# A change to a kernel

A Trainium2 kernel in raw Bass. Each change is traced through the code before it is run; then its result is given, and at the end why.

## The inputs

The reference program's inputs, by name, type and shape:

~~~text
x: float32 [32, 128, 256]
ctx_1024: float32 [32, 128, 256]
mask_BxSxS2_ff1: float32 [32, 128, 128]
L0_xattn_Wq: float32 [256, 256]
L0_xattn_bq: float32 [256]
L0_xattn_Wk: float32 [256, 256]
L0_xattn_bk: float32 [256]
L0_xattn_Wv: float32 [256, 256]
L0_xattn_bv: float32 [256]
L0_ffn_w1: float32 [1024, 256]
L0_ffn_b1: float32 [1024]
L0_ffn_w2: float32 [256, 1024]
L0_ffn_b2: float32 [256]
L1_xattn_Wq: float32 [256, 256]
L1_xattn_bq: float32 [256]
L1_xattn_Wk: float32 [256, 256]
L1_xattn_bk: float32 [256]
L1_xattn_Wv: float32 [256, 256]
L1_xattn_bv: float32 [256]
L1_xattn_Wo: float32 [256, 256]
L1_xattn_bo: float32 [256]
L1_ffn_router_w: float32 [8, 256]
L1_ffn_router_b: float32 [8]
L1_ffn_experts_inter: float32 [8, 256, 1024]
L1_ffn_experts_out: float32 [8, 1024, 256]
~~~

## The kernel

This version passes the check below. Parts that the changes do not touch are left out, as marked.

~~~python
from contextlib import ExitStack
import concourse.bass as bass
from concourse import mybir
F32 = mybir.dt.float32
F32R = mybir.dt.float32r
BF16 = mybir.dt.bfloat16
I32 = mybir.dt.int32
ALU = mybir.AluOpType
ACT = mybir.ActivationFunctionType
AX = mybir.AxisListType
P = 128
D = 256
KC = D // P
NH = 16
HD = D // NH
NI = 1024
IC = NI // P
NE = 8
B = 32
GB = 4
NG = B // GB
GT = GB * P
UH = 8
NU = GB * NH // UH
NT = 6
SR = NT * HD
EPS = 1e-5
MASKED = 10000.0
# ... lines 29 to 34 stand in the diff
WQ, WK, WV, WO = (0, 3), (1, 4), (2, 5), 6
def build(nc, x, ctxT, mask, wT, bq, bk, bv, bo, w1, w1T, b1, w2T, b2, rwT, rb, e1, e2, out):
# ... lines 37 to 44 left out
    with ctx:
        def sb(name, shape, dt=F32):
            return ctx.enter_context(nc.sbuf_tensor(name, shape, dt))
        def sem(name):
            return ctx.enter_context(nc.semaphore(name))
        w_hi = sb("w_hi", [P, 7, KC, D], F32R)
        w_lo = sb("w_lo", [P, 7, KC, D], F32R)
# ... lines 52 to 57 left out
        bv_sb = sb("bv_sb", [P, 2, D])
# ... lines 59 to 67 left out
        ones = sb("ones", [P, P])
        half = sb("half", [P, GB])
# ... lines 70 to 75 stand in the diff
        stats = sb("stats", [P, GB, 6])
        mv = sb("mv", [P, GB, 2])
# ... lines 78 to 81 left out
        xm_hi = sb("xm_hi", [P, KC, GT], F32R)
        xm_lo = sb("xm_lo", [P, KC, GT], F32R)
        c_raw = sb("c_raw", [P, KC, GT])
        c_hi = sb("c_hi", [P, KC, GT], F32R)
        c_lo = sb("c_lo", [P, KC, GT], F32R)
        pf = sb("pf", [P, KC, GT])
        parts = sb("parts", [P, 3, KC, GT], BF16)
        v_sb = sb("v_sb", [P, 2, GB, NH, HD + 1])
# ... lines 90 to 105 left out
        h_hi = sb("h_hi", [P, 3, GT], F32R)
        h_lo = sb("h_lo", [P, 3, GT], F32R)
        ew_raw = sb("ew_raw", [P, RING, 2 * D])
        ew_hi = sb("ew_hi", [P, RING, 2 * D], F32R)
        ew_lo = sb("ew_lo", [P, RING, 2 * D], F32R)
# ... lines 111 to 119 left out
        ps = ctx.enter_context(nc.psum_tensor("ps", [P, 8, 512], F32))
# ... lines 121 to 123 left out
        s_wload = [sem("s_wload_a"), sem("s_wload_b")]
# ... lines 125 to 127 left out
        s_whi = sem("s_weights_hi")
# ... lines 129 to 136 left out
        s_chi = sem("s_ctx_hi")
        s_clo = sem("s_ctx_lo")
        s_kvmm = sem("s_kv_products")
        s_vev = sem("s_v_evacuated")
        s_qmm = sem("s_q_products")
        s_pev = sem("s_projection_evacuated")
        s_ph = sem("s_part0")
# ... lines 144 to 146 left out
        s_scr = sem("s_parts_in_dram")
# ... lines 148 to 163 left out
        s_exp = sem("s_exp")
        s_pv = sem("s_pv")
# ... lines 166 to 184 left out
        s_fy = sem("s_ffn_scaled")
# ... lines 186 to 191 left out
        s_x3 = sem("s_x3")
# ... lines 193 to 199 left out
        s_ewhi = sem("s_expert_chunk_hi")
        s_ewlo = sem("s_expert_chunk_lo")
        s_m1 = sem("s_moe_up")
        s_mhhi = sem("s_moe_h_hi")
        s_mhlo = sem("s_moe_h_lo")
        s_m2 = sem("s_moe_down")
# ... lines 206 to 231 left out
        def count(value):
            return max(value, 0) if isinstance(value, int) else value
        def ln_index(stage, g):
            if stage == 3:
# ... lines 236 to 245 stand in the diff
            return 4 * g + 3 if isinstance(g, int) and g == NG - 1 else 4 * g + 4
        def ln_stats(dve, src, t):
# ... lines 248 to 276 left out
        def ln_scalar(act, t, hi):
            for c in range(KC):
                act.wait_ge(s_xtmm, KC * t + c + 1)
                act.activation(hi[:, c, :], ps[:, 6 + c, :], ACT.Copy).then_inc(s_xhi, 1)
        def split_products(pe, dst, l_hi, l_lo, r_hi, r_lo, n):
            terms = [(l, r) for c in range(n) for l, r in ((l_hi, r_hi), (l_hi, r_lo), (l_lo, r_hi))
                     for l, r in ((l(c), r(c)),)]
            for k, (l, r) in enumerate(terms):
                mm = pe.matmul(dst, l, r, start=(k == 0), stop=(k == len(terms) - 1))
            return mm
# ... lines 287 to 311 stand in the diff
            act.activation(c_hi[:], c_raw[:], ACT.Copy).then_inc(s_chi, 1)
# ... lines 313 to 326 stand in the diff
            for n in range(KC):
# ... lines 328 to 331 left out
                act.activation(pf[:, n, :], ps[:, n, :], ACT.Identity,
                               bias=bq_sb[:, l, n:n + 1], scale=QK_SCALE).then_inc(s_pev, 1)
        def q_tensor(pe, l, g, t):
            for c in range(KC):
                pe.wait_ge(s_xhi, KC * t + c + 1)
                for n in range(KC):
                    for w in (w_hi, w_lo):
                        pe.matmul(ps[:, n, :], w[:, WQ[l], c, n * P:(n + 1) * P], xT_hi[:, c, :],
                                  start=(c == 0 and w is w_hi), stop=False)
            pe.wait_ge(s_xlo, KC * t + KC)
            for n in range(KC):
                for c in range(KC):
# ... lines 344 to 353 stand in the diff
        def rest_pool(pool, p):
            pool.wait_ge(s_ph, p + 1)
            pool.tensor_tensor(pf[:], pf[:], parts[:, 0], ALU.subtract).then_inc(s_pr, 1)
        def part2_pool(pool, p):
            pool.wait_ge(s_pm, p + 1)
            pool.tensor_tensor(parts[:, 2], pf[:], parts[:, 1], ALU.subtract).then_inc(s_pl, 1)
        def v_vector(dve, l, g, batches):
            v = 2 * g + l
            for b in batches:
                dve.wait_ge(s_kvmm, 6 * v + KC + b + 1)
# ... lines 364 to 372 stand in the diff
        def stack_load(sp, dst, scr, part_of, s, p, v, halves=(0, 1)):
            for hf_ in halves:
                if hf_ == 0:
                    sp.wait_ge(s_scr, 16 * (p + 1))
                cols = slice(hf_ * GT // 2, (hf_ + 1) * GT // 2)
                sp.wait_ge(s_stmm, count(NU * (v - 1) + NU // 2 * (hf_ + 1)))
                for j, part in enumerate(part_of):
                    sp.dma_start(dst[j * HD:(j + 1) * HD, :, cols],
                                 scr[part].rearrange("(h d) n -> d h n", d=HD)[:, :, cols]).then_inc(s[hf_], 16)
        def max_scores(pe, v, b, u, masked):
# ... lines 383 to 386 left out
            rows = slice(b * P, (b + 1) * P)
# ... lines 388 to 429 left out
        def transposed_out(pe, v, b):
            pe.wait_ge(s_pvc, GB * v + b + 1)
            pe.wait_ge(s_mtc, GB * v + min(b + 1 + AHEAD // 2, GB))
            pe.wait_ge(s_att, GB * v + b)
            for n in range(4):
                mm = pe.transpose(ps[:, 7, n * P:(n + 1) * P], pvs[:, b % 2, n * P:(n + 1) * P], ident[:])
            mm.then_inc(s_otmm, 1)
        def attention_products(pe, l, g, masked):
# ... lines 438 to 440 left out
            def scores_for_max(n):
                max_scores(pe, v, n // 2, n % 2, masked)
            def transposed_max(b):
                pe.wait_ge(s_mpk, GB * v + b + 1)
                pe.wait_ge(s_mtc, GB * v + b)
                if b == 0 and l == 0:
                    pe.wait_ge(s_wolo, KC * g)
                if b > AHEAD // 2:
                    pe.wait_ge(s_att, GB * v + b - AHEAD // 2)
                pe.transpose(ps_bf[0:2 * NH, 0:P], mpack[:, b % 2, :], identb[:]).then_inc(s_mtmm, 1)
            def shifted_scores(n):
                b, u = divmod(n, 2)
                j = NU * v + n
# ... lines 454 to 462 stand in the diff
                for k in range(UH):
# ... lines 464 to 471 left out
            def product_with_values(n):
                b, u = divmod(n, 2)
                pe.wait_ge(s_exp, NU * v + n + 1)
                if u == 0:
                    pe.wait_ge(s_pvc, GB * v + b)
                for k in range(UH):
                    h = UH * u + k
                    q = 32 * (h % 4)
# ... lines 480 to 490 stand in the diff
                    scores_for_max(n + AHEAD)
                if n + 1 < NU:
# ... lines 493 to 498 left out
        def attention_vector(dve, l, g, column=None):
            v = 2 * g + l
            def row_max(n):
                b, u = divmod(n, 2)
                for a in range(2):
                    dve.wait_ge(s_smm, 2 * (NU * v + n) + a + 1)
                    dve.tensor_reduce(mneg[:, b % 2, u * UH + 4 * a:u * UH + 4 * (a + 1)],
                                      ps[:, a, :].rearrange("p (h k) -> p h k", k=P),
                                      AX.X, ALU.max, negate=True).then_inc(s_max, 1)
                if u == 1:
                    dve.wait_ge(s_max, 2 * (NU * v + n + 1))
                    dve.wait_ge(s_mtmm, count(GB * v + b - 1))
                    dve.tensor_copy(mpack[:, b % 2, 0:NH], mneg[:, b % 2]).then_inc(s_mhi, 1)
                    dve.wait_ge(s_mhi, GB * v + b + 1)
                    dve.tensor_tensor(mpack[:, b % 2, NH:2 * NH], mneg[:, b % 2],
                                      mpack[:, b % 2, 0:NH], ALU.subtract).then_inc(s_mpk, 1)
            def normalise(b):
                dve.wait_ge(s_otmm, GB * v + b + 1)
                o = ps[:, 7, :].rearrange("p (h d) -> p h d", d=32)
                dve.reciprocal(rsum[:, b % 2, :], o[:, :, HD]).then_inc(s_rs, 1)
# ... lines 519 to 523 left out
                        dve.wait_ge(s_x1, GB * (g + 1))
# ... lines 525 to 534 stand in the diff
                if n % 2 == 0 and n > 0:
                    normalise(n // 2 - 1)
            normalise(GB - 1)
        def attention_scalar(act, l, g):
            v = 2 * g + l
            def max_copy(b):
                act.wait_ge(s_mtmm, GB * v + b + 1)
                act.wait_ge(s_mrow[b % 2], 32 * (2 * v + b // 2))
                act.activation(mrow[:, b % 2, :], ps_bf[0:2 * NH, 0:P], ACT.Copy).then_inc(s_mtc, 1)
            def exponential(n):
                j = NU * v + n
                act.wait_ge(s_stmm, j + 1)
                act.wait_ge(s_pv, count(j - 1))
                u = n % 2
                act.activation(prob[:, u, :], ps[:, 2 + 2 * u:4 + 2 * u, :], ACT.Exp).then_inc(s_exp, 1)
            def out_copy(b):
# ... lines 551 to 562 stand in the diff
                        max_copy((n + AHEAD) // 2)
        def attention_sync(sp, l, g):
            v = 2 * g + l
            for b in range(GB):
                sp.wait_ge(s_mtc, GB * v + b + 1)
# ... lines 568 to 576 stand in the diff
            dve.wait_ge(s_mask, 16 * (g + 1))
            dve.wait_ge(s_mflmm, g)
            dve.tensor_scalar(mdiff[:], mask_raw[:], 1.0, 0.0, ALU.not_equal, ALU.add,
                              accum_out=mcnt[:]).then_inc(s_mcnt, 1)
# ... lines 581 to 601 left out
        def ffn_tensor(pe, g, t):
# ... lines 603 to 607 left out
            def up(i):
                pe.wait_ge(s_gelu, IC * g + i - 1)
                up_part(i, xT_hi)
                up_part(i, xT_lo).then_inc(s_f1, 1)
            def down(i):
                for m, s in ((h_hi, s_fhi), (h_lo, s_flo)):
                    pe.wait_ge(s, IC * g + i + 1)
                    for b in range(GB):
                        mm = pe.matmul(ps[:, 2 + b // 2, (b % 2) * D:(b % 2 + 1) * D],
                                       m[:, i % 3, b * P:(b + 1) * P], sign2[:, i, :],
                                       start=(i == 0 and m is h_hi and b % 2 == 0),
                                       stop=(i == IC - 1 and m is h_lo), skip_group_check=True)
                mm.then_inc(s_f2, 1)
# ... lines 621 to 630 left out
        def ffn_scalar(act, g):
            for i in range(IC):
                act.wait_ge(s_f1, IC * g + i + 1)
                act.wait_ge(s_flo, count(IC * g + i - 1))
                if i == 0:
# ... lines 636 to 645 stand in the diff
                dve.wait_ge(s_fhi, n + 1)
                dve.tensor_tensor(h_lo[:, i % 3, :], hf[:, i % 2, :], h_hi[:, i % 3, :].bitcast(F32),
                                  ALU.subtract).then_inc(s_flo, 1)
# ... lines 649 to 651 left out
            for n in range(2):
                dve.tensor_tensor(y[:, 2 * n:2 * n + 2, :], ps[:, 2 + n, :].rearrange("p (b d) -> p b d", d=D),
                                  alpha2[:].unsqueeze(1).broadcast_to([P, 2, D]), ALU.mult).then_inc(s_fy, 1)
            for n in range(2):
                dve.wait_ge(s_fy, 2 * g + n + 1)
# ... lines 657 to 702 left out
        def router_tensor(pe, t):
            pe.wait_ge(s_xhi, KC * t + KC)
            pe.wait_ge(s_xlo, KC * t + KC)
            for b in range(GB):
                rows = slice(b * P, (b + 1) * P)
# ... lines 708 to 743 left out
        def expert_sync(sp, e, chunks):
            for i in chunks:
                n = IC * e + i
                r = i % RING
                if i >= RING:
                    sp.wait_ge(s_ewlo, n - RING + 1)
                sp.dma_start(ew_raw[:, r, 0:D].rearrange("p (c n) -> p c n", n=P), e1_c[e, i]).then_inc(s_ew[r], 16)
                sp.dma_start(ew_raw[:, r, D:2 * D], e2_c[e, i]).then_inc(s_ew[r], 16)
        def expert_split_scalar(act, e, i):
            n = IC * e + i
            r = i % RING
            act.wait_ge(s_ew[r], 32 * (2 * e + i // RING + 1))
            if i >= RING:
                act.wait_ge(s_m2, n - RING + 1)
            act.activation(ew_hi[:, r, :], ew_raw[:, r, :], ACT.Copy).then_inc(s_ewhi, 1)
        def expert_pool(pool, e, chunks):
            for i in chunks:
# ... lines 761 to 812 stand in the diff
                dve.scalar_tensor_tensor(out=acc[:, b], in0=ps[:, 4 + b // 2, (b % 2) * D:(b % 2 + 1) * D],
                                         scalar=column(b), in1=acc[:, b], op0=ALU.mult,
                                         op1=ALU.add).then_inc(s_macc, 1)
# ... lines 816 to 953 left out
        def _(sp):
# ... lines 955 to 959 left out
            for n in range(3):
                sp.dma_start(prob[:].rearrange("p u n -> p (u n)")[:, n * 2 * D:(n + 1) * 2 * D]
                             .rearrange("p (c d) -> p c d", d=D),
                             wT[4 + n].rearrange("(c p) d -> p c d", p=P)).then_inc(s_wload[1], 16)
            sp.dma_start(mask_raw[:], mask_g[0]).then_inc(s_mask, 16)
            sp.wait_ge(s_wlo, 1)
            sp.dma_start(ew_raw[:].rearrange("p r (a n) -> p (r a n)", a=1).rearrange("p (c n) -> p c n", c=KC),
                         w1T.rearrange("(c p) n -> p c n", p=P)).then_inc(s_wload[0], 16)
# ... lines 968 to 976 stand in the diff
                scratch_store(sp, q_scr[l], query_split(l, g))
            def load_k(l, g, halves=(0, 1)):
                stack_load(sp, ks, k_scr[l], K_PART, s_ks, key_split(l, g), 2 * g + l, halves)
            def load_q(l, g, halves=(0, 1)):
# ... lines 981 to 1007 stand in the diff
                        load_k(0, g + 1, (hf_,))
# ... lines 1009 to 1014 stand in the diff
            with sp.Fori(1, NG - 1) as g:
                body(g, False)
            body(NG - 1, True)
            expert_sync(sp, NG - 1, range(IC))
            general(sp, general_sync)
            sp.wait_ge(s_macc, GB * NE)
            sp.dma_start(out_g[0], acc[:]).then_inc(s_first, 16)
            sp.wait_ge(s_first, 16)
            sp.wait_ge(s_out, 16 * NG)
        @block.gpsimd
        def _(pool):
# ... lines 1026 to 1052 left out
            part2_pool(pool, 1)
            mask_pool(pool, 0)
            def store(g):
# ... lines 1056 to 1070 stand in the diff
                    part2_pool(pool, key_split(0, g + 1))
                bo_pool(pool, g, ln_index(2, g))
                if not last:
                    ln_pool(pool, ln_index(0, g + 1))
                rest_pool(pool, query_split(1, g))
                part2_pool(pool, query_split(1, g))
# ... lines 1077 to 1084 stand in the diff
            pool.wait_ge(s_x3, 2)
            pool.dma_start(acc[:], xr[:]).then_inc(s_out, 16)
            ln_pool(pool, ln_index(3, 0))
# ... lines 1088 to 1095 left out
        def _(act):
            act.wait_ge(s_small, SMALL)
            act.wait_ge(s_wload[0], 64)
            raw_a = ew_raw[:].rearrange("p r (c d) -> p r c d", d=D)
            raw_b = prob[:].rearrange("p u n -> p (u n)")
            act.activation(w_hi[:, 0:4], raw_a, ACT.Copy).then_inc(s_whi, 1)
            ctx_scalar(act, 0)
# ... lines 1103 to 1139 stand in the diff
            ln_scalar(act, ln_index(3, 0), xm_hi)
            router_scalar(act)
            with act.Fori(1, NG - 1) as g:
# ... lines 1143 to 1150 stand in the diff
            dve.memset(ps[:, 6, :], 0.0).then_inc(s_zero, 1)
            dve.memset(ks[SR:SR + 2, :, :], 1.0).then_inc(s_zero, 1)
# ... lines 1153 to 1156 left out
            dve.wait_ge(s_whi, 1)
            dve.tensor_tensor(w_lo[:, 0:4], raw_a, w_hi[:, 0:4].bitcast(F32), ALU.subtract).then_inc(s_wlo, 1)
            dve.wait_ge(s_whi, 2)
            dve.tensor_tensor(w_lo[:, 4:7].rearrange("p a c d -> p (a c d)"), raw_b[:, 0:6 * D],
                              w_hi[:, 4:7].rearrange("p a c d -> p (a c d)").bitcast(F32),
# ... lines 1162 to 1173 stand in the diff
            dve.tensor_reduce(alpha1[:], raw_b.rearrange("p (i d) -> p i d", d=D), AX.X, ALU.add,
                              apply_absolute_value=True).then_inc(s_alpha, 1)
            dve.wait_ge(s_alpha, 1)
            dve.tensor_scalar(alpha1[:], alpha1[:], 1.0 / D, None, ALU.mult).then_inc(s_alpha, 1)
            dve.wait_ge(s_whi, 5)
            dve.tensor_tensor(rw_lo[:], rw_raw[:], rw_hi[:].bitcast(F32), ALU.subtract).then_inc(s_wlo, 1)
            dve.wait_ge(s_a2mm, 1)
            dve.tensor_scalar(alpha2[:], ps[:, 5, 0:D], 1.0 / NI, None, ALU.mult).then_inc(s_alpha, 1)
# ... lines 1182 to 1207 stand in the diff
                    ln = ln_index(0, g + 1)
# ... lines 1209 to 1225 stand in the diff
                wo_vector(dve, g)
            body(0, False, None)
            dve.wait_ge(s_x3, 2)
# ... lines 1229 to 1232 left out
            dve.wait_ge(s_route, 1)
            dve.wait_ge(s_out, 16)
# ... lines 1235 to 1241 stand in the diff
        def _(pe):
            pe.wait_ge(s_const, CONSTS)
# ... lines 1244 to 1248 left out
            pe.wait_ge(s_vev, GB)
# ... lines 1250 to 1257 left out
            pe.wait_ge(s_pev, 2 * KC)
            pe.wait_ge(s_xlo, KC)
# ... lines 1260 to 1270 stand in the diff
                    kv_tensor(pe, 0, g + 1)
                ln_tensor(pe, ln_index(2, g))
                if not last:
                    pe.wait_ge(s_vev, GB * (2 * g + 3))
                q_tensor(pe, 1, g, ln_index(2, g))
                if not last:
# ... lines 1277 to 1288 stand in the diff
                if not last:
# ... lines 1290 to 1295 left out
            pe.wait_ge(s_max, 2 * NU * 2)
            router_tensor(pe, ln_index(3, 0))
            router_count_tensor(pe)
            pe.wait_ge(s_carry, 1)
# ... lines 1300 to 1307 stand in the diff
CONSTS = 9
# ... lines 1309 to 1342 left out
~~~

## The check

Each version is built for the chip and then run in the instruction-level simulator with its race detector on. The run must end, and the outputs must be finite and agree with the reference within bounds. A version can fail by a data race, a semaphore race, a deadlock, NaN or inf, wrong values, a read of memory that it has not written, or a refusal by the build. The simulator fills memory that was never written with NaN and refuses most reads of bytes that still belong to an earlier tile.

## Change 1, to the kernel above

~~~diff
--- before.py
+++ after.py
@@ -29,6 +29,7 @@
 CAPACITY = B * P // NE
 RING = 4
 AHEAD = 6
+EARLY = 3
 QK_SCALE = float(HD) ** -0.5
 Q_PART = (0, 0, 1, 1, 0, 2)
 K_PART = (0, 1, 0, 1, 2, 0)
@@ -70,6 +71,7 @@
         eps = sb("eps", [P, GB])
         far = sb("far", [P, GB])
         carrier = sb("carrier", [P, 1])
+        warm = sb("warm", [P, 1])
         xa = sb("xa", [P, GB, D])
         xr = sb("xr", [P, GB, D])
         xn = sb("xn", [P, GB, D])
@@ -236,10 +238,15 @@
                 return 4
             late = 1 if not isinstance(g, int) or g > 1 or (g == 1 and stage > 0) else 0
             return 3 * g + stage + late
+        def g_is_later(g):
+            return not isinstance(g, int) or g > 0
         def key_split(l, g):
             if l == 1:
                 return 4 * g + 2
             return 0 if isinstance(g, int) and g == 0 else 4 * g - 1
+        def last_query_split(g):
+            last = isinstance(g, int) and g == NG - 1
+            return query_split(1, g) if last else query_split(0, g + 1)
         def query_split(l, g):
             if l == 0:
                 return 4 * g + 1
@@ -287,25 +294,28 @@
         def kv_tensor(pe, l, g):
             v = 2 * g + l
             p = key_split(l, g)
-            pe.wait_ge(s_chi, g + 1)
-            pe.wait_ge(s_clo, g + 1)
             for n in range(KC):
-                cols = slice(n * P, (n + 1) * P)
-                split_products(pe, ps[:, n, :],
-                               lambda c: w_hi[:, WK[l], c, cols], lambda c: w_lo[:, WK[l], c, cols],
-                               lambda c: c_hi[:, c, :], lambda c: c_lo[:, c, :], KC).then_inc(s_kvmm, 1)
-                if l == 1 and n == 0:
-                    transposed_out(pe, 2 * g, GB - 1)
+                key_products(pe, l, g, n, n)
             for b in range(GB):
-                rows = slice(b * P, (b + 1) * P)
                 if b < 2:
                     pe.wait_ge(s_pev, KC * p + b + 1)
                 else:
                     pe.wait_ge(s_vev, GB * v + b - 1)
-                split_products(pe, ps[:, b % 2, 0:D],
-                               lambda c: c_hi[:, c, rows], lambda c: c_lo[:, c, rows],
-                               lambda c: w_hi[:, WV[l], c, :], lambda c: w_lo[:, WV[l], c, :],
-                               KC).then_inc(s_kvmm, 1)
+                value_products(pe, l, g, b, ps[:, b % 2, 0:D])
+        def key_products(pe, l, g, n, bank):
+            pe.wait_ge(s_clo, g + 1)
+            cols = slice(n * P, (n + 1) * P)
+            split_products(pe, ps[:, bank, :],
+                           lambda c: w_hi[:, WK[l], c, cols], lambda c: w_lo[:, WK[l], c, cols],
+                           lambda c: c_hi[:, c, :], lambda c: c_lo[:, c, :], KC).then_inc(s_kvmm, 1)
+        def value_products(pe, l, g, b, dst):
+            rows = slice(b * P, (b + 1) * P)
+            split_products(pe, dst,
+                           lambda c: c_hi[:, c, rows], lambda c: c_lo[:, c, rows],
+                           lambda c: w_hi[:, WV[l], c, :], lambda c: w_lo[:, WV[l], c, :],
+                           KC).then_inc(s_kvmm, 1)
+        def value_place(l, b):
+            return ps[:, b % 2, 0:D] if l == 0 else ps[:, 4 + b // 2, (b % 2) * D:(b % 2 + 1) * D]
         def ctx_scalar(act, g):
             act.wait_ge(s_ctx, 16 * (g + 1))
             act.wait_ge(s_kvmm, 6 * 2 * g)
@@ -313,14 +323,15 @@
         def ctx_pool(pool, g):
             pool.wait_ge(s_chi, g + 1)
             pool.tensor_tensor(c_lo[:], c_raw[:], c_hi[:].bitcast(F32), ALU.subtract).then_inc(s_clo, 1)
-        def k_scalar(act, l, g):
+        def k_scalar(act, l, g, chunks=range(KC)):
             p = key_split(l, g)
+            first_bank = 0 if l == 0 else 2
             if l == 0:
                 act.wait_ge(s_flo, count(IC * g))
-            for n in range(KC):
+            for n in chunks:
                 act.wait_ge(s_kvmm, 6 * (2 * g + l) + n + 1)
                 act.wait_ge(s_pl, p)
-                act.activation(pf[:, n, :], ps[:, n, :], ACT.Identity,
+                act.activation(pf[:, n, :], ps[:, first_bank + n, :], ACT.Identity,
                                bias=bk_sb[:, l, n:n + 1]).then_inc(s_pev, 1)
         def q_scalar(act, l, g):
             p = query_split(l, g)
@@ -344,10 +355,10 @@
                     mm = pe.matmul(ps[:, n, :], w_hi[:, WQ[l], c, n * P:(n + 1) * P], xT_lo[:, c, :],
                                    start=False, stop=(c == KC - 1))
                 mm.then_inc(s_qmm, 1)
-        def part0_vector(dve, p):
-            dve.wait_ge(s_pev, KC * (p + 1))
-            dve.wait_ge(s_scr, 16 * p)
-            dve.tensor_copy(parts[:, 0], pf[:]).then_inc(s_ph, 1)
+        def part0_scalar(act, p):
+            act.wait_ge(s_pev, KC * (p + 1))
+            act.wait_ge(s_scr, 16 * p)
+            act.activation(parts[:, 0], pf[:], ACT.Copy).then_inc(s_ph, 1)
         def part1_vector(dve, p):
             dve.wait_ge(s_pr, p + 1)
             dve.tensor_copy(parts[:, 1], pf[:]).then_inc(s_pm, 1)
@@ -364,9 +375,18 @@
                 if b == 0:
                     dve.wait_ge(s_pv, count(NU * (v - 1)))
                 dve.tensor_tensor(v_sb[:, l, b, :, 0:HD],
-                                  ps[:, b % 2, 0:D].rearrange("p (h d) -> p h d", d=HD),
+                                  value_place(l, b).rearrange("p (h d) -> p h d", d=HD),
                                   bv_sb[:, l, :].rearrange("p (h d) -> p h d", d=HD),
                                   ALU.add).then_inc(s_vev, 1)
+        def v_pair_vector(dve, g, b):
+            v = 2 * g + 1
+            dve.wait_ge(s_kvmm, 6 * v + KC + b + 2)
+            dve.wait_ge(s_pv, count(NU * (v - 1)))
+            dve.tensor_tensor(v_sb[:, 1, b:b + 2, :, 0:HD],
+                              ps[:, 4 + b // 2, :].rearrange("p (b h d) -> p b h d", h=NH, d=HD),
+                              bv_sb[:, 1, :].rearrange("p (h d) -> p h d", d=HD).unsqueeze(1)
+                              .broadcast_to([P, 2, NH, HD]),
+                              ALU.add).then_inc(s_vev, 2)
         def scratch_store(sp, scr, p):
             sp.wait_ge(s_pl, p + 1)
             sp.dma_start(scr.rearrange("t (c p) n -> p t c n", p=P), parts[:, :, :, :]).then_inc(s_scr, 16)
@@ -454,9 +474,13 @@
                 pe.wait_ge(s_mrow[b % 2], 32 * (2 * v + b // 2 + 1))
                 pe.wait_ge(s_exp, count(j - 1))
                 if n == 0 and l == 0:
-                    pe.wait_ge(s_x3, 2 * g)
+                    pe.wait_ge(s_pev, KC * (key_split(1, g) + 1))
+                elif n == 1 and l == 0:
+                    pe.wait_ge(s_vev, GB * (v + 2))
+                elif n == 0 and g_is_later(g):
+                    pe.wait_ge(s_mhlo, IC * g)
                 elif n == 0:
-                    pe.wait_ge(s_fy, 2 * (g + 1))
+                    pe.wait_ge(s_fy, 2)
                 elif n == 1 and l == 1:
                     pe.wait_ge(s_macc, GB * g)
                 rows = slice(b * P, (b + 1) * P)
@@ -480,11 +504,50 @@
                     mm = pe.matmul(ps[q:q + HD + 1, 6, (h // 4) * P:(h // 4 + 1) * P],
                                    v_sb[:, l, b, h, :], prob[:, u, k * P:(k + 1) * P], start=True, stop=True)
                 mm.then_inc(s_pv, 1)
-            for n in range(AHEAD):
-                scores_for_max(n)
-                if n % 2 == 0 and n > 0:
-                    transposed_max(n // 2 - 1)
-            transposed_max(AHEAD // 2 - 1)
+            if l == 0:
+                scores_for_max(0)
+                scores_for_max(1)
+                pe.wait_ge(s_x3, 2 * g)
+                key_products(pe, 1, g, 0, 2)
+                scores_for_max(2)
+                transposed_max(0)
+                key_products(pe, 1, g, 1, 3)
+                scores_for_max(3)
+                scores_for_max(4)
+                transposed_max(1)
+                value_products(pe, 1, g, 0, value_place(1, 0))
+                value_products(pe, 1, g, 1, value_place(1, 1))
+                scores_for_max(5)
+                value_products(pe, 1, g, 2, value_place(1, 2))
+                value_products(pe, 1, g, 3, value_place(1, 3))
+                transposed_max(2)
+            else:
+                if g_is_later(g):
+                    pe.wait_ge(s_fy, 2 * (g + 1))
+                    expert_up(pe, g - 1, 3)
+                    expert_up(pe, g - 1, 4)
+                    expert_up(pe, g - 1, 5)
+                    expert_down(pe, g - 1, 3)
+                pe.wait_ge(s_pev, KC * (last_query_split(g) + 1))
+                scores_for_max(0)
+                if g_is_later(g):
+                    expert_up(pe, g - 1, 6)
+                    expert_down(pe, g - 1, 4)
+                scores_for_max(1)
+                if g_is_later(g):
+                    expert_up(pe, g - 1, 7)
+                    expert_down(pe, g - 1, 5)
+                scores_for_max(2)
+                transposed_max(0)
+                if g_is_later(g):
+                    expert_down(pe, g - 1, 6)
+                scores_for_max(3)
+                if g_is_later(g):
+                    expert_down(pe, g - 1, 7)
+                scores_for_max(4)
+                transposed_max(1)
+                scores_for_max(5)
+                transposed_max(2)
             shifted_scores(0)
             for n in range(NU):
                 if n + AHEAD < NU:
@@ -525,10 +588,26 @@
                 dve.tensor_tensor(att[:, b].rearrange("p (h d) -> p h d", d=HD), o[:, :, 0:HD],
                                   rsum[:, b % 2, :].unsqueeze(2).broadcast_to([P, NH, HD]),
                                   ALU.mult).then_inc(s_att, 1)
-            for n in range(AHEAD):
-                row_max(n)
-                if n == 3 and column is not None:
-                    expert_add(dve, g - 1, column)
+            if l == 0:
+                for n in range(AHEAD):
+                    row_max(n)
+                for b in (0, 2):
+                    v_pair_vector(dve, g, b)
+                part1_vector(dve, key_split(1, g))
+            else:
+                later = g_is_later(g)
+                if later:
+                    expert_low(dve, g - 1, 5)
+                row_max(0)
+                if later:
+                    expert_low(dve, g - 1, 6)
+                row_max(1)
+                if later:
+                    expert_low(dve, g - 1, 7)
+                for n in range(2, AHEAD):
+                    row_max(n)
+                    if n == 3 and later:
+                        expert_add(dve, g - 1, column)
             for n in range(NU):
                 if n + AHEAD < NU:
                     row_max(n + AHEAD)
@@ -551,12 +630,22 @@
                 act.wait_ge(s_pv, NU * v + 2 * b + 2)
                 act.wait_ge(s_otmm, count(GB * v + b - 1))
                 act.activation(pvs[:, b % 2, :], ps[:, 6, :], ACT.Copy).then_inc(s_pvc, 1)
-            for b in range(AHEAD // 2):
-                max_copy(b)
+            if l == 0:
+                k_scalar(act, 1, g, range(0, 1))
+                max_copy(0)
+                k_scalar(act, 1, g, range(1, 2))
+                part0_scalar(act, key_split(1, g))
+                max_copy(1)
+                max_copy(2)
+            else:
+                for b in range(AHEAD // 2):
+                    max_copy(b)
             exponential(0)
             for n in range(NU):
                 if n + 1 < NU:
                     exponential(n + 1)
+                if l == 0 and g_is_later(g) and 0 <= n - 3 < EARLY:
+                    expert_split_scalar(act, g - 1, n - 3)
                 if n % 2:
                     out_copy(n // 2)
                     if n + AHEAD < NU:
@@ -568,9 +657,13 @@
                 for k in range(2):
                     sp.dma_start(qs[SR + k:SR + k + 1, :, b * P:(b + 1) * P],
                                  mrow[k * NH:(k + 1) * NH, b % 2, :]).then_inc(s_mrow[b % 2], 16)
+                if l == 0 and b == AHEAD // 2 - 1 and g_is_later(g):
+                    expert_sync(sp, g - 1, range(RING))
         def x1_pool(pool, g):
             pool.wait_ge(s_out, 16 * g)
             for b in range(GB):
+                if g_is_later(g) and b < EARLY:
+                    expert_pool(pool, g - 1, range(b, b + 1))
                 pool.wait_ge(s_att, GB * 2 * g + b + 1)
                 pool.tensor_tensor(xr[:, b], xa[:, b], att[:, b], ALU.add).then_inc(s_x1, 1)
         def mask_vector(dve, g):
@@ -636,10 +729,14 @@
                     act.wait_ge(s_pl, 4 * g + 3)
                 act.activation(hf[:, i % 2, :], ps[:, i % 2, :], ACT.Gelu,
                                bias=b1_sb[:, i:i + 1], scale=alpha1[:, i:i + 1]).then_inc(s_gelu, 1)
+                if g_is_later(g) and 1 <= i <= 4:
+                    expert_split_scalar(act, g - 1, EARLY + i - 1)
         def ffn_vector(dve, g):
             for i in range(IC):
                 n = IC * g + i
                 dve.wait_ge(s_gelu, n + 1)
+                if g_is_later(g) and i < EARLY:
+                    dve.wait_ge(s_m2, n - IC + 1)
                 if i >= 3:
                     dve.wait_ge(s_f2, n - 2)
                 dve.tensor_copy(h_hi[:, i % 3, :], hf[:, i % 2, :]).then_inc(s_fhi, 1)
@@ -761,52 +858,42 @@
                 pool.wait_ge(s_ewhi, IC * e + i + 1)
                 pool.tensor_tensor(ew_lo[:, i % RING, :], ew_raw[:, i % RING, :],
                                    ew_hi[:, i % RING, :].bitcast(F32), ALU.subtract).then_inc(s_ewlo, 1)
-        def expert_tensor(pe, e):
-            def up(i):
-                n = IC * e + i
-                r = i % RING
-                if i >= 2:
-                    pe.wait_ge(s_mhlo, n - 1)
-                pe.wait_ge(s_ewhi, n + 1)
-                pe.wait_ge(s_ewlo, n + 1)
-                split_products(pe, ps[:, i % 2, :],
-                               lambda c: ew_hi[:, r, c * P:(c + 1) * P], lambda c: ew_lo[:, r, c * P:(c + 1) * P],
-                               lambda c: xm_hi[:, c, :], lambda c: xm_lo[:, c, :], KC).then_inc(s_m1, 1)
-            def down(i):
-                n = IC * e + i
-                r = i % RING
-                pe.wait_ge(s_mhhi, n + 1)
-                for k, (m, w) in enumerate(((h_hi, ew_hi), (h_hi, ew_lo), (h_lo, ew_hi))):
-                    if k == 2:
-                        pe.wait_ge(s_mhlo, n + 1)
-                    for b in range(GB):
-                        mm = pe.matmul(ps[:, 4 + b // 2, (b % 2) * D:(b % 2 + 1) * D],
-                                       m[:, i % 3, b * P:(b + 1) * P], w[:, r, D:2 * D],
-                                       start=(i == 0 and k == 0 and b % 2 == 0),
-                                       stop=(i == IC - 1 and k == 2), skip_group_check=True)
-                mm.then_inc(s_m2, 1)
-            up(0)
-            up(1)
-            for i in range(IC):
-                if i + 2 < IC:
-                    up(i + 2)
-                down(i)
-        def expert_scalar(act, e):
-            for i in range(IC):
-                n = IC * e + i
-                act.wait_ge(s_m1, n + 1)
-                if i >= 3:
-                    act.wait_ge(s_m2, n - 2)
-                act.activation(h_hi[:, i % 3, :], ps[:, i % 2, :], ACT.Relu).then_inc(s_mhhi, 1)
-                if i >= 1 and i - 1 + RING < IC:
-                    expert_split_scalar(act, e, i - 1 + RING)
-        def expert_vector(dve, e):
-            for i in range(IC):
-                n = IC * e + i
-                dve.wait_ge(s_mhhi, n + 1)
-                dve.scalar_tensor_tensor(out=h_lo[:, i % 3, :], in0=ps[:, i % 2, :], scalar=0.0,
-                                         in1=h_hi[:, i % 3, :].bitcast(F32), op0=ALU.max,
-                                         op1=ALU.subtract).then_inc(s_mhlo, 1)
+        def hidden_bank(i):
+            return i % 2 + (0 if i < EARLY else 2)
+        def expert_up(pe, e, i):
+            n = IC * e + i
+            r = i % RING
+            if i >= 2:
+                pe.wait_ge(s_mhlo, n - 1)
+            pe.wait_ge(s_ewhi, n + 1)
+            pe.wait_ge(s_ewlo, n + 1)
+            split_products(pe, ps[:, hidden_bank(i), :],
+                           lambda c: ew_hi[:, r, c * P:(c + 1) * P], lambda c: ew_lo[:, r, c * P:(c + 1) * P],
+                           lambda c: xm_hi[:, c, :], lambda c: xm_lo[:, c, :], KC).then_inc(s_m1, 1)
+        def expert_down(pe, e, i):
+            n = IC * e + i
+            r = i % RING
+            pe.wait_ge(s_mhhi, n + 1)
+            for k, (m, w) in enumerate(((h_hi, ew_hi), (h_hi, ew_lo), (h_lo, ew_hi))):
+                if k == 2:
+                    pe.wait_ge(s_mhlo, n + 1)
+                for b in range(GB):
+                    mm = pe.matmul(ps[:, 4 + b // 2, (b % 2) * D:(b % 2 + 1) * D],
+                                   m[:, i % 3, b * P:(b + 1) * P], w[:, r, D:2 * D],
+                                   start=(i == 0 and k == 0 and b % 2 == 0),
+                                   stop=(i == IC - 1 and k == 2), skip_group_check=True)
+            mm.then_inc(s_m2, 1)
+        def expert_relu(act, e, i):
+            n = IC * e + i
+            act.wait_ge(s_m1, n + 1)
+            if i >= 3:
+                act.wait_ge(s_m2, n - 2)
+            act.activation(h_hi[:, i % 3, :], ps[:, hidden_bank(i), :], ACT.Relu).then_inc(s_mhhi, 1)
+        def expert_low(dve, e, i):
+            dve.wait_ge(s_mhhi, IC * e + i + 1)
+            dve.scalar_tensor_tensor(out=h_lo[:, i % 3, :], in0=ps[:, hidden_bank(i), :], scalar=0.0,
+                                     in1=h_hi[:, i % 3, :].bitcast(F32), op0=ALU.max,
+                                     op1=ALU.subtract).then_inc(s_mhlo, 1)
         def expert_add(dve, e, column):
             dve.wait_ge(s_m2, IC * (e + 1))
             for b in range(GB):
@@ -968,9 +1055,6 @@
             sp.wait_ge(s_wlo, 2)
             sp.dma_start(prob[:].rearrange("p u n -> p (u n)").rearrange("p (i d) -> p i d", d=D),
                          w1.rearrange("(i p) d -> p i d", p=P)).then_inc(s_wload[1], 16)
-            sp.wait_ge(s_whi, 3)
-            sp.dma_start(ew_raw[:].rearrange("p r n -> p (r n)").rearrange("p (i d) -> p i d", d=D),
-                         w2T.rearrange("(i p) d -> p i d", p=P)).then_inc(s_wload[0], 16)
             def store_k(l, g):
                 scratch_store(sp, k_scr[l], key_split(l, g))
             def store_q(l, g):
@@ -981,27 +1065,24 @@
                 stack_load(sp, qs, q_scr[l], Q_PART, s_qs, query_split(l, g), 2 * g + l, halves)
             def body(g, last):
                 attention_sync(sp, 0, g)
+                store_k(1, g)
+                load_k(1, g)
                 if not last:
                     sp.wait_ge(s_clo, g + 1)
                     sp.dma_start(c_raw[:], ctx_g[g + 1]).then_inc(s_ctx, 16)
-                if not isinstance(g, int) or g > 0:
-                    expert_sync(sp, g - 1, range(RING))
-                if not last:
                     sp.wait_ge(s_x1, GB * (g + 1))
                     sp.dma_start(xa[:], x_g[g + 1]).then_inc(s_x, 16)
                     sp.wait_ge(s_mcnt, g + 1)
                     sp.wait_ge(s_mparts, g + 1)
                     sp.dma_start(mask_raw[:], mask_g[g + 1]).then_inc(s_mask, 16)
-                store_k(1, g)
-                load_k(1, g)
+                if g_is_later(g):
+                    expert_sync(sp, g - 1, range(RING, IC))
                 if not last:
                     store_k(0, g + 1)
                 store_q(1, g)
                 load_q(1, g)
                 if not last:
                     store_q(0, g + 1)
-                if not isinstance(g, int) or g > 0:
-                    expert_sync(sp, g - 1, range(RING, IC))
                 attention_sync(sp, 1, g)
                 if not last:
                     for hf_ in range(2):
@@ -1009,6 +1090,9 @@
                         load_q(0, g + 1, (hf_,))
             store_k(0, 0)
             load_k(0, 0)
+            sp.wait_ge(s_whi, 3)
+            sp.dma_start(ew_raw[:].rearrange("p r n -> p (r n)").rearrange("p (i d) -> p i d", d=D),
+                         w2T.rearrange("(i p) d -> p i d", p=P)).then_inc(s_wload[0], 16)
             store_q(0, 0)
             load_q(0, 0)
             body(0, False)
@@ -1056,15 +1140,15 @@
                 pool.wait_ge(s_x3, 2 * (g + 1))
                 pool.dma_start(out_g[g], xr[:]).then_inc(s_out, 16)
             def body(g, last):
+                rest_pool(pool, key_split(1, g))
+                part2_pool(pool, key_split(1, g))
                 x1_pool(pool, g)
                 ln_pool(pool, ln_index(1, g))
-                rest_pool(pool, key_split(1, g))
-                part2_pool(pool, key_split(1, g))
                 b2_pool(pool, g, ln_index(1, g))
                 if not last:
                     ctx_pool(pool, g + 1)
-                if not isinstance(g, int) or g > 0:
-                    expert_pool(pool, g - 1, range(RING))
+                if g_is_later(g):
+                    expert_pool(pool, g - 1, range(EARLY, IC - 1))
                 ln_pool(pool, ln_index(2, g))
                 if not last:
                     rest_pool(pool, key_split(0, g + 1))
@@ -1077,8 +1161,8 @@
                 if not last:
                     rest_pool(pool, query_split(0, g + 1))
                     part2_pool(pool, query_split(0, g + 1))
-                if not isinstance(g, int) or g > 0:
-                    expert_pool(pool, g - 1, range(RING, IC))
+                if g_is_later(g):
+                    expert_pool(pool, g - 1, range(IC - 1, IC))
                 if not last:
                     mask_pool(pool, g + 1)
             body(0, False)
@@ -1103,37 +1187,52 @@
             act.wait_ge(s_wload[1], 48)
             act.activation(w_hi[:, 4:7].rearrange("p a c d -> p (a c d)"), raw_b[:, 0:6 * D], ACT.Copy).then_inc(s_whi, 1)
             k_scalar(act, 0, 0)
+            part0_scalar(act, 0)
             ln_scalar(act, 0, xT_hi)
             q_scalar(act, 0, 0)
             act.wait_ge(s_wload[0], 80)
             act.activation(sign1[:].rearrange("p c n -> p (c n)"), ew_raw[:].rearrange("p r n -> p (r n)"),
                            ACT.Sign).then_inc(s_whi, 1)
+            part0_scalar(act, 1)
             act.wait_ge(s_wload[0], 96)
             act.activation(sign2[:].rearrange("p i d -> p (i d)"), ew_raw[:].rearrange("p r n -> p (r n)"),
                            ACT.Sign).then_inc(s_whi, 1)
             act.activation(rw_hi[:], rw_raw[:], ACT.Copy).then_inc(s_whi, 1)
             act.wait_ge(s_alpha, 1)
             act.activation(raw_b, ew_raw[:].rearrange("p r n -> p (r n)"), ACT.Abs).then_inc(s_abs, 1)
+            def table(function):
+                act.activation(warm[:], half[:, 0:1], function)
             def body(g, last):
                 attention_scalar(act, 0, g)
-                k_scalar(act, 1, g)
-                if not isinstance(g, int) or g > 0:
-                    for i in range(RING):
-                        expert_split_scalar(act, g - 1, i)
+                table(ACT.Gelu)
+                if g_is_later(g):
+                    for i in range(EARLY):
+                        expert_relu(act, g - 1, i)
                 ln_scalar(act, ln_index(1, g), xT_hi)
                 if not last:
                     ctx_scalar(act, g + 1)
                 ffn_scalar(act, g)
+                table(ACT.Exp)
                 if not last:
                     k_scalar(act, 0, g + 1)
+                    part0_scalar(act, key_split(0, g + 1))
                 ln_scalar(act, ln_index(2, g), xT_hi)
                 q_scalar(act, 1, g)
+                part0_scalar(act, query_split(1, g))
                 if not last:
                     ln_scalar(act, ln_index(0, g + 1), xT_hi)
                     q_scalar(act, 0, g + 1)
-                if not isinstance(g, int) or g > 0:
+                if g_is_later(g):
                     act.wait_ge(s_f2, IC * (g + 1))
-                    expert_scalar(act, g - 1)
+                    expert_relu(act, g - 1, 3)
+                    expert_relu(act, g - 1, 4)
+                if not last:
+                    part0_scalar(act, query_split(0, g + 1))
+                if g_is_later(g):
+                    expert_relu(act, g - 1, 5)
+                    expert_split_scalar(act, g - 1, IC - 1)
+                    expert_relu(act, g - 1, 6)
+                    expert_relu(act, g - 1, 7)
                 attention_scalar(act, 1, g)
                 wo_scalar(act, g)
             body(0, False)
@@ -1143,8 +1242,11 @@
                 body(g, False)
             body(NG - 1, True)
             for i in range(RING):
-                expert_split_scalar(act, NG - 1, i)
-            expert_scalar(act, NG - 1)
+                expert_split_scalar(act, NE - 1, i)
+            for i in range(IC):
+                expert_relu(act, NE - 1, i)
+                if 1 <= i <= RING:
+                    expert_split_scalar(act, NE - 1, RING + i - 1)
             general(act, general_scalar)
         @block.vector
         def _(dve):
@@ -1162,12 +1264,10 @@
                               ALU.subtract).then_inc(s_wlo, 1)
             dve.wait_ge(s_x, 16)
             ln_stats(dve, xa, 0)
-            part0_vector(dve, 0)
             part1_vector(dve, 0)
             v_vector(dve, 0, 0, range(GB))
             ln_norm(dve, xa, 0)
             ln_low(dve, 0, xT_hi, xT_lo)
-            part0_vector(dve, 1)
             part1_vector(dve, 1)
             mask_vector(dve, 0)
             dve.wait_ge(s_wload[1], 64)
@@ -1182,26 +1282,25 @@
             mask_flag_vector(dve, 0)
             def body(g, last, column):
                 attention_vector(dve, 0, g)
-                ln, p = ln_index(1, g), key_split(1, g)
+                ln = ln_index(1, g)
+                if g_is_later(g):
+                    expert_low(dve, g - 1, 0)
                 dve.wait_ge(s_x1, GB * (g + 1))
                 ln_stats(dve, xr, ln)
-                part0_vector(dve, p)
-                v_vector(dve, 1, g, range(0, 2))
+                if g_is_later(g):
+                    expert_low(dve, g - 1, 1)
+                    expert_low(dve, g - 1, 2)
                 ln_norm(dve, xr, ln)
-                part1_vector(dve, p)
-                v_vector(dve, 1, g, range(2, GB))
                 ln_low(dve, ln, xT_hi, xT_lo)
                 ffn_vector(dve, g)
                 ln = ln_index(2, g)
                 dve.wait_ge(s_x2, 2 * (g + 1))
                 ln_stats(dve, xr, ln)
                 if not last:
-                    p = key_split(0, g + 1)
-                    part0_vector(dve, p)
                     v_vector(dve, 0, g + 1, range(0, 2))
                 ln_norm(dve, xr, ln)
                 if not last:
-                    part1_vector(dve, p)
+                    part1_vector(dve, key_split(0, g + 1))
                     v_vector(dve, 0, g + 1, range(2, GB))
                 ln_low(dve, ln, xT_hi, xT_lo)
                 if not last:
@@ -1209,17 +1308,15 @@
                     dve.wait_ge(s_x, 16 * (g + 2))
                     ln_stats(dve, xa, ln)
                     ln_norm(dve, xa, ln)
-                p = query_split(1, g)
-                part0_vector(dve, p)
-                part1_vector(dve, p)
+                    mask_vector(dve, g + 1)
+                part1_vector(dve, query_split(1, g))
                 if not last:
                     ln_low(dve, ln, xT_hi, xT_lo)
-                    p = query_split(0, g + 1)
-                    part0_vector(dve, p)
-                    part1_vector(dve, p)
-                    mask_vector(dve, g + 1)
-                if column is not None:
-                    expert_vector(dve, g - 1)
+                if g_is_later(g):
+                    expert_low(dve, g - 1, 3)
+                    expert_low(dve, g - 1, 4)
+                if not last:
+                    part1_vector(dve, query_split(0, g + 1))
                 attention_vector(dve, 1, g, column)
                 if not last:
                     mask_flag_vector(dve, g + 1)
@@ -1235,7 +1332,8 @@
             with dve.Fori(1, NG - 1) as g:
                 body(g, False, lambda b: route[:, b, bass.ds(g - 1, 1)])
             body(NG - 1, True, lambda b: route[:, b, NG - 2:NG - 1])
-            expert_vector(dve, NG - 1)
+            for i in range(IC):
+                expert_low(dve, NE - 1, i)
             expert_add(dve, NG - 1, lambda b: route[:, b, NG - 1:NG])
             general(dve, general_vector)
         @block.tensor
@@ -1260,11 +1358,19 @@
             def body(g, last):
                 attention_tensor(pe, 0, g)
                 pe.wait_ge(s_max, 2 * NU * (2 * g + 1))
-                kv_tensor(pe, 1, g)
+                pe.wait_ge(s_exp, NU * (2 * g + 1))
+                if g_is_later(g):
+                    expert_up(pe, g - 1, 0)
+                transposed_out(pe, 2 * g, GB - 1)
+                if g_is_later(g):
+                    expert_up(pe, g - 1, 1)
+                    expert_up(pe, g - 1, 2)
+                    for i in range(EARLY):
+                        expert_down(pe, g - 1, i)
                 pe.wait_ge(s_att, GB * (2 * g + 1))
                 ln_tensor(pe, ln_index(1, g))
-                pe.wait_ge(s_vev, GB * (2 * g + 2))
-                pe.wait_ge(s_exp, NU * (2 * g + 1))
+                if g_is_later(g):
+                    pe.wait_ge(s_mhlo, IC * g - IC + EARLY)
                 ffn_tensor(pe, g, ln_index(1, g))
                 pe.wait_ge(s_gelu, IC * (g + 1))
                 if not last:
@@ -1277,12 +1383,6 @@
                     ln_tensor(pe, ln_index(0, g + 1))
                     pe.wait_ge(s_pev, KC * (query_split(1, g) + 1))
                     q_tensor(pe, 0, g + 1, ln_index(0, g + 1))
-                    pe.wait_ge(s_pev, KC * (query_split(0, g + 1) + 1))
-                else:
-                    pe.wait_ge(s_pev, KC * (query_split(1, g) + 1))
-                if not isinstance(g, int) or g > 0:
-                    expert_tensor(pe, g - 1)
-                    pe.wait_ge(s_mhlo, IC * g)
                 attention_tensor(pe, 1, g)
                 transposed_out(pe, 2 * g + 1, GB - 1)
                 pe.wait_ge(s_exp, NU * (2 * g + 2))
@@ -1300,8 +1400,13 @@
             with pe.Fori(1, NG - 1) as g:
                 body(g, False)
             body(NG - 1, True)
-            expert_tensor(pe, NG - 1)
             pe.wait_ge(s_x3, 2 * NG)
+            expert_up(pe, NE - 1, 0)
+            expert_up(pe, NE - 1, 1)
+            for i in range(IC):
+                if i + 2 < IC:
+                    expert_up(pe, NE - 1, i + 2)
+                expert_down(pe, NE - 1, i)
             pe.wait_ge(s_macc, GB * NE)
             general(pe, general_tensor)
 SMALL = 16 * 9
~~~

### Trace

1. Hunks in order.
- `EARLY = 3`; new SBUF `warm` [P,1]; helpers `g_is_later`, `last_query_split`.
- `kv_tensor` split into `key_products` and `value_products`; the `s_chi` wait is dropped; `value_place` puts l=1 values in banks 4, 5.
- `k_scalar` reads banks 2, 3 for l=1.
- `part0` moves from DVE to ACT (`pf` to `parts[:,0]`, `s_ph`).
- `v_pair_vector`: banks 4, 5 to `v_sb`, `s_vev` += 2.
- `shifted_scores` waits change; the attention prologues interleave k/v products (l=0) and expert chunks 3..7 (l=1) on PE.
- `expert_sync`, `expert_pool`, `expert_split_scalar` move; `ffn_vector` gains an `s_m2` wait.
- Expert code split per chunk; `hidden_bank`: 0,1,0,3,2,3,2,3.
- SP order: `w2T` load later, `store_k/load_k(1,g)` earlier. Pool order changes.
- ACT gains `table()` writing `warm` from `half`; bodies reordered on all engines, and the tail on PE.

2. `warm`. `table(function)` is `act.activation(warm[:], half[:, 0:1], function)`, with no `then_inc` and no wait. It runs twice per body: `table(ACT.Gelu)` after `attention_scalar(act, 0, g)` and `table(ACT.Exp)` after `ffn_scalar`. Nothing reads `warm`, so these are write-after-write pairs. The Trainium skill, PSUM — Partial Sum Buffer, gives ScalarE a strict FIFO queue. Is completion ordered? After `table(Gelu)` ACT runs `ln_scalar`, incrementing `s_xhi`; ACT's later waits on `s_f1` depend on PE's reads of `xT_hi`. That chain starts at a later ACT instruction and not at the `warm` write itself. The other printed same-engine reuses on ACT carry a semaphore, for example `part0_scalar` waiting on `s_pev`. No printed line attaches one to `warm`. The writer of `half` is left out; by body 0 ACT has waited on long chains. This stays a possible race.

3. Expert partial sum in banks 4, 5. `expert_down(g-1, 0..2)` now runs after attention l=0, with `start` at i=0, k=0, b even, and chunks 3..7 follow in attention l=1. Does anything write banks 4, 5 between them? `ffn_tensor` uses banks 0, 1 for up and `2 + b // 2` for down. `kv_tensor(0, g+1)` and `q_tensor` use 0, 1; `ln_scalar` reads 6, 7. No printed line touches 4, 5 there. Before down(0): `pe.wait_ge(s_exp, NU * (2 * g + 1))` covers the exponential reads of 4, 5. `shifted_scores(1)` at l=1 waits `s_macc >= GB * g`, after `expert_add`. Closed.

4. l=0 prologue, banks 2..5. `key_products(1,g,0,2)` follows `pe.wait_ge(s_x3, 2 * g)`, the wait that formerly guarded `shifted_scores(0)` into the same banks. Banks 4, 5: the last exponentials of v-1 are covered by `pe.wait_ge(s_exp, NU * (2 * g + 2))` in the previous body. `value_products` writes b=0 with start into bank 4 columns 0:256, then b=1 with start into 256:512. Each group finishes before the next start, which clears bits and not data. DVE reads bank 4 only after `s_kvmm >= 6v+KC+2`, both halves done. `shifted_scores(0)` waits `s_pev >= KC*(4g+3)`; for g=0 that is 6: k(0,0) 2, q(0,0) 2, k(1,0) 2. `shifted_scores(1)` waits `s_vev >= 4*(v+2)` = 8 at g=0: 4 + 2 + 2. Counts agree.

5. `c_hi`/`c_raw`. `key_products` waits on `s_clo`, and `ctx_pool` increments it after `s_chi`, so the dropped wait is implied. `ctx_scalar(g+1)` waits `s_kvmm >= 12(g+1)`, all l=1 products. Ordered.

6. `pf` and `hf`. `k_scalar(1,g)` waits `s_pl >= 4g+2`, the query(0,g) split at p=4g+1. `ffn_scalar` waits `s_pl >= 4g+3` before writing `hf`, which suggests an alias of `pf` whose definition is left out; part2 of p=4g+2 meets it. `part0_scalar` waits `s_pev`, and `s_scr >= 16p` frees `parts`.

7. Cycle test in l=0. ACT: k chunk 0, `max_copy(0)`, k chunk 1, part0, `max_copy(1)`. PE's `transposed_max(1)` needs `s_mtc >= 1`, met by `max_copy(0)`. `part0_scalar` needs `s_scr >= 16(4g+2)`, i.e. `store_q(0,g)`, issued earlier. DVE `part1_vector` needs Pool's `rest_pool`, first in Pool's body, which needs part0. SP's `expert_sync(range(RING))` has no waits for i<4. `load_k(1,g)` waits on `s_stmm` of v=2g; the context and expert DMAs behind it are needed later. No cycle appears.

8. `ew_raw` slots for i<4 without waits. For g=2, e=1: the previous readers are split(0,7) on ACT and `expert_pool(0,7)`. SP has waited `s_mtc` from ACT after PE's `transposed_max(2)` of v=4, and PE passed `s_ewhi`, `s_ewlo >= 8` in `expert_up(0,7)`. For g=1, the Abs read of `ew_raw` precedes through `alpha2` lines partly left out. `ew_hi` writes for i<3 have no `s_m2` wait; ACT is behind `s_stmm`, incremented by matmuls after the previous downs, and matmuls complete in order. Closed.

9. Ring order in the FFN. ACT splits chunks 3..6 after gelu 1..4. Chunk 4 waits `s_m2 >= n-3`, down(0), done before the FFN; chunk 6 needs down(2). Its DMA needs `s_ewlo` for i-4, and chunk 7's DMA needs pool(3). Pool runs `b2_pool` first, then chunks 3..6. SP's `store_k(0,g+1)` sits behind chunk 7's DMA, so behind pool(3), which precedes Pool's `rest_pool(key_split(0,g+1))`. `b2_pool` is left out. Split(7) waits down(3): PE up3, up4, up5 (needs `s_mhlo` of low 3), down3; ACT relu 3, 4, part0, relu 5 (needs down 2), split 7. Pool's `expert_pool(7)` follows rest/part2 of query(0,g+1), whose part0 precedes split 7. This resolves.

10. `h_hi`/`h_lo` slots. `ffn_vector` i<3 waits `s_m2 >= 8g+i-7 = 8(g-1)+i+1`, down(i): matching. Early relu 0..2 overwrite slots last read by down(5..7) of the previous expert; `s_m1` from a later matmul orders that. Relu 3 follows `s_f2 >= IC(g+1)`. `expert_low(3)` writes `h_lo` behind `s_mhhi`. Banks 3, 2: up3 follows `s_fy`; up5 waits low 3; `shifted_scores(0)` waits `s_mhlo >= IC*g`. Banks 0, 1: up2 waits low 0; FFN waits `s_mhlo >= 8(g-1)+3`. ACT relu and DVE low on one bank are serialised by `s_mhhi`. Relu 1 on bank 1 and low 0 on bank 0 differ.

11. Tail. `expert_up(NE-1, ·)` follows `s_x3 >= 2NG`. i=2 uses bank 0 after low 0, i=3 bank 3, i=4 bank 2. Split(4+i-1) after relu(i) waits down(i-1): PE issues up(i+2) before down(i). Split 4 needs down 0, behind up2 only. up4 needs split 4, before down2; relu 2 needs only up2. It runs.

12. Weighing. The cross-engine counts, bank hand-overs and slot reuses traced all close on printed waits. The one new access without any semaphore is the repeated ACT write to `warm`, made every group on every schedule; the Trainium skill does not say whether a later instruction's completion orders an earlier same-engine write. Cross-engine chains started by later ACT increments lie between every pair of these writes, and the kernel relies on such chains elsewhere. The forecast is a pass, the riskiest access being `warm`, bridged from `table(ACT.Gelu)` to `table(ACT.Exp)` by `ln_scalar`'s `s_xhi` increment and ACT's `s_f1` waits, with a race as the main alternative.

Verdict before the run: it passes the check (chance of passing: 57 in 100).

### Result

The version passed the check.

## Why change 1 passed

A near version failed with a data race:

~~~text
PsumBankConflict: PSUM bank conflict (core 0): DVE READ(ps) and the earlier PE WRITE(ps) both use PSUM bank 5, partitions 0-31, and nothing orders them: the earlier instruction is PE instruction #151 and engine DVE is only synchronized with PE instructions through #145.
Prior Instruction I-4129 :  PE Matmult out=[dt.float32@ps_set+2816:[[4096, 128], [1, 256]]] in=[dt.float32r@w_hi_set+2816:[[3584, 128], [1, 256]], dt.float32r@c_lo_set+896:[[1024, 128], [1, 128]]] start_tensor_calc=False stop_tensor_calc=True tile_size=(128, 128) tile_position=(0, 0)  update:S[s_kv_products]++1
[cut]
~~~

From that version to this one:

~~~diff
--- before.py
+++ after.py
@@ -379,4 +379,13 @@
                                   bv_sb[:, l, :].rearrange("p (h d) -> p h d", d=HD),
                                   ALU.add).then_inc(s_vev, 1)
+        def v_pair_vector(dve, g, b):
+            v = 2 * g + 1
+            dve.wait_ge(s_kvmm, 6 * v + KC + b + 2)
+            dve.wait_ge(s_pv, count(NU * (v - 1)))
+            dve.tensor_tensor(v_sb[:, 1, b:b + 2, :, 0:HD],
+                              ps[:, 4 + b // 2, :].rearrange("p (b h d) -> p b h d", h=NH, d=HD),
+                              bv_sb[:, 1, :].rearrange("p (h d) -> p h d", d=HD).unsqueeze(1)
+                              .broadcast_to([P, 2, NH, HD]),
+                              ALU.add).then_inc(s_vev, 2)
         def scratch_store(sp, scr, p):
             sp.wait_ge(s_pl, p + 1)
@@ -583,5 +592,6 @@
                 for n in range(AHEAD):
                     row_max(n)
-                v_vector(dve, 1, g, range(GB))
+                for b in (0, 2):
+                    v_pair_vector(dve, g, b)
                 part1_vector(dve, key_split(1, g))
             else:
~~~

The weakest place is the l=1 value products. `value_place(1, b)` puts two batches in one bank: b=0 and 1 in bank 4, b=2 and 3 in bank 5. The deciding rule is in the Trainium skill, PSUM — Partial Sum Buffer: two engines in one bank and quadrant collide even on disjoint columns. The message enforces it.

The near version called `v_vector(dve, 1, g, range(GB))`, which waits for `6 * v + KC + b + 1`. With v=1 and b=2 that is 11, so DVE read columns 0:256 of bank 5 without waiting for batch 3's writes to 256:512. The message matches batch 3's last matmul: `ps_set+2816` is 5·512+256, and `c_lo_set+896` is 512+3·128. DVE was synchronized through #145, and #146 to #151 is one group of six matmuls. Bank 4 likely escaped because `row_max(5)` waits on scores issued after batch 1.

This version holds through `dve.wait_ge(s_kvmm, 6 * v + KC + b + 2)` in `v_pair_vector`: 10 for b=0 and 12 for b=2, both halves complete. `then_inc(s_vev, 2)` keeps the count at four per v.

`v_vector` still serves l=0 safely. Batches alternate banks 0 and 1, and PE waits `s_vev >= GB * v + b - 1` before reusing one.

The `warm` writes stand in this passing version. The chip was not run.

The trace in hindsight. One sentence of step 10 holds only from g=2: at g=1 expert 0 has no previous expert, and the slots that early relu 0..2 overwrite were last read by the FFN downs of g=0; `s_m1` from a later matmul orders that too. Step 4 decided it with "both halves done", but worked only bank 4 (`6v+KC+2`, 10 at v=1). The near version broke on bank 5, where the same wait gives 12. Step 12 ranked `warm` as the riskiest access; the access shown to matter was the DVE read of bank 5. The pass settles the `warm` doubt of step 2 for the race detector only. Steps 2, 6, 8 and 9 rested partly on left-out lines: the writer of `half`, the guessed alias of `hf` and `pf`, the `alpha2` chain at g=1, and `b2_pool`.

To carry over. When a change packs two matmul outputs into one PSUM bank and quadrant, check that the reader's wait, or an earlier wait of its engine, covers the last PE write to that bank, not only the group whose columns it reads, unless that write itself waits for the reader, and run the count for each shared bank.
